# A change to a kernel

A Trainium2 kernel in raw Bass. Each change is traced through the code before it is run; then its result is given, and at the end why.

## The inputs

From the reference program:

~~~python
kernel_name = 'mk_seq_preln_d1_jaxref_r4_48b1ac'
~~~

The reference program's inputs, by name, type and shape:

~~~text
L0_attn_q_x: float32 [16, 512, 256]
L0_attn_ln1_w: float32 [256]
L0_attn_ln1_b: float32 [256]
L0_attn_wq: float32 [256, 256]
L0_attn_bq: float32 [256]
L0_attn_wk: float32 [256, 256]
L0_attn_bk: float32 [256]
L0_attn_wv: float32 [256, 256]
L0_attn_bv: float32 [256]
L0_attn_wo: float32 [256, 256]
L0_attn_bo: float32 [256]
L0_attn_ln2_w: float32 [256]
L0_attn_ln2_b: float32 [256]
L0_attn_fc_w: float32 [256, 1024]
L0_attn_fc_b: float32 [1024]
L0_attn_proj_w: float32 [1024, 256]
L0_attn_proj_b: float32 [256]
L0_ffn_gate_w: float32 [8, 256]
L0_ffn_w_up: float32 [8, 768, 256]
L0_ffn_w_down: float32 [8, 256, 384]
L0_ffn_sg_gate: float32 [384, 256]
L0_ffn_sg_up: float32 [384, 256]
L0_ffn_sg_down: float32 [256, 384]
~~~

## The kernel

This version passes the check below. Parts that the changes do not touch are left out, as marked.

~~~python
from contextlib import ExitStack
import concourse.bass as bass
from concourse import mybir
FP32 = mybir.dt.float32
BF16 = mybir.dt.bfloat16
INT32 = mybir.dt.int32
UINT32 = mybir.dt.uint32
ALU = mybir.AluOpType
ACT = mybir.ActivationFunctionType
AX = mybir.AxisListType
P = 128
TOKENS = 16 * 512
D = 256
KC = D // P
HEADS = 16
HD = D // HEADS
MLP = 4 * D
FCH = MLP // P
EXPERTS = 8
HALF = 384
HCH = HALF // P
TPB = 4
BLOCK = TPB * P
BLOCKS = TOKENS // BLOCK
EPS = 1e-5
REGION = TOKENS + P
SORTED_TILES = 2 * TOKENS // P + EXPERTS - 1
SPARE_TILES = EXPERTS
ROW = D + 4
C_TOK, C_W0, C_W1, C_E0 = D, D + 1, D + 2, D + 3
EXW = KC * 2 * HALF + HCH * D
POOL_TILE = 3
DVE_HEADS = 12
POOL_HEADS = HEADS - DVE_HEADS
ORDER = (POOL_TILE, 0, 1, 2)
POOL_STEPS, DVE_STEPS = 23, 82
HE = HD + 1
def build(nc, x, wqkv, b_tok, ln1w, ln1b, ln2w, ln2b, wo, fc_w, fc_b, proj_w, gate_w, sg_up, sg_down,
          experts, out):
    ctx = ExitStack()
    with ctx:
        def sb(name, shape, dt=FP32):
            return ctx.enter_context(nc.sbuf_tensor(name, shape, dt))
        def sem(name):
            return ctx.enter_context(nc.semaphore(name))
        x_blk = x.rearrange("(b t p) d -> b p t d", t=TPB, p=P)
        out_blk = out[0:TOKENS, :].rearrange("(b t p) d -> b p t d", t=TPB, p=P)
        rows_sorted = nc.dram_tensor("rows_sorted", [EXPERTS * REGION + SPARE_TILES * P, ROW], FP32,
# ... lines 49 to 70 left out
        fqk_pool = sb("fqk_pool", [P, 2, HEADS, HD])
        prod = sb("prod", [P, HEADS * HE * HD])
        prod_pool = sb("prod_pool", [P, HEADS * HE * HD])
        qkv = [sb(f"qkv{j}", [P, HEADS, HE]) for j in range(2)]
# ... lines 75 to 108 left out
        slot_w = sb("slot_w", [P, 2, TPB, EXPERTS])
        slot = sb("slot", [P, 2 * TPB], INT32)
        tok = sb("tok", [P, TPB])
        pad_row = sb("pad_row", [P, ROW])
        pad_at = sb("pad_at", [P, EXPERTS], INT32)
        iota_p = sb("iota_p", [P, 1])
        def carver(buffer):
            used = [0]
            def piece(n):
                used[0] += n
                assert used[0] <= buffer.shape[1]
                return buffer[:, used[0] - n:used[0]]
            return piece
        piece, piece_pool = carver(prod), carver(prod_pool)
        xg = [piece(ROW) for _ in range(2)]
        xgT = [piece(D) for _ in range(2)]
        hg = piece(HALF)
        hact = piece(HALF)
        hgT = [piece(HALF) for _ in range(2)]
        tab_e = piece(SORTED_TILES)
        tab_ei = piece(SORTED_TILES).bitcast(INT32)
        tab_row = piece(SORTED_TILES).bitcast(INT32)
        tiles_f = piece(EXPERTS)
        tiles_to = piece(EXPERTS)
        cnt_i = piece(EXPERTS).bitcast(INT32)
        w_row = [piece(1) for _ in range(2)]
        tok_i = [piece(1).bitcast(INT32) for _ in range(2)]
        w_tmp = piece(2)
        meta = piece(ROW - D)
        yg = [piece_pool(D) for _ in range(2)]
        tab_first = piece_pool(SORTED_TILES)
        iota_k = piece_pool(SORTED_TILES)
        bias_hi = prod_pool[:, 0:5 * D // 2].bitcast(BF16)
        def bank(name):
            return ctx.enter_context(nc.psum_tensor(name, [P, 512], FP32))
        p_xT, p_q0, p_q1, p_core, p_b0, p_b1, p_b2, p_b3 = (
            bank(n) for n in ("p_xT", "p_q0", "p_q1", "p_core", "p_b0", "p_b1", "p_b2", "p_b3"))
        shared_bank = (p_b0, p_b2, p_b3)
        LOGITS, RANKS = 0, 2 * TPB * EXPERTS
        gate_bank, up_bank, y_bank = (p_q0, p_b0), (p_q1, p_b1), (p_b2, p_b3)
        weights_in = [sem(f"weights_in{j}") for j in range(3)]
        experts_in = sem("experts_in")
        pool_const = sem("pool_const")
        const_ready = sem("const_ready")
        tmp_ready = sem("tmp_ready")
        bias_ready = sem("bias_ready")
        xin_loaded = sem("xin_loaded")
        ln1_var = sem("ln1_var")
        ln1_std = sem("ln1_std")
        ln1_scale = sem("ln1_scale")
        xhat_ready = sem("xhat_ready")
        scale_ready = sem("scale_ready")
        xT_psum = sem("xT_psum")
        xnT_ready = sem("xnT_ready")
        qkv_psum = sem("qkv_psum")
        qkv_taken = sem("qkv_taken")
        feat_ready = sem("feat_ready")
        pool_v_used = sem("pool_v_used")
        pool_qkv = sem("pool_qkv")
        share_ready = sem("share_ready")
# ... lines 169 to 198 left out
        scattered = sem("scattered")
        up_psum = sem("up_psum")
        up_taken = sem("up_taken")
        shared_h = sem("shared_h")
        down_psum = sem("down_psum")
        out_ready = sem("out_ready")
        out_stored = sem("out_stored")
        dve_done = sem("dve_done")
        pool_done = sem("pool_done")
        init_stored = sem("init_stored")
        pads_at = sem("pads_at")
        pads_stored = sem("pads_stored")
        waits_passed = sem("waits_passed")
        tables_ready = sem("tables_ready")
        xg_loaded = [sem(f"xg_loaded{j}") for j in range(2)]
        xg_meta = sem("xg_meta")
        w_ready = sem("w_ready")
        gT_psum = sem("gT_psum")
        gT_ready = sem("gT_ready")
        gate_psum = sem("gate_psum")
        gu_psum = sem("gu_psum")
        g_act = sem("g_act")
        hg_ready = sem("hg_ready")
        hgT_psum = sem("hgT_psum")
        hgT_ready = sem("hgT_ready")
        y_psum = sem("y_psum")
        y_ready = sem("y_ready")
        added = sem("added")
        def wait(eng, s, value):
            if not isinstance(value, int) or value > 0:
                eng.wait_ge(s, value)
        def stand_alone(eng):
            eng.sem_inc(waits_passed, 1)
        class Chain:
            def __init__(self, eng, s):
                self.eng, self.s, self.base, self.n = eng, s, 0, 0
            def __call__(self, ins):
                self.later(ins)
                self.sync()
            def later(self, ins):
                self.n += 1
                ins.then_inc(self.s, 1)
                return self.n
            def reached(self, n):
                self.eng.wait_ge(self.s, self.base + n)
            def sync(self):
                self.eng.wait_ge(self.s, self.base + self.n)
            def enter(self, done, per_round):
                self.before, self.per_round = self.base + self.n, per_round
                self.base, self.n = self.before + done * per_round, 0
            def leave(self, rounds):
                assert self.n == self.per_round, f"{self.n} steps in a round"
                self.base, self.n = self.before + rounds * self.per_round, 0
        def announce(eng, ins, s, value):
            ins.then_inc(s, 1)
            eng.wait_ge(s, value)
        FIRST, LAST = 3, BLOCKS
        block = ctx.enter_context(nc.Block())
        @block.sync
        def _(sp):
            sp.dma_start(xin[:], x_blk[0]).then_inc(xin_loaded, 16)
            for dst, src in ((wqkv_sb, wqkv), (ln_sb[:, 0, :], ln1w), (ln_sb[:, 1, :], ln1b),
                             (ln_sb[:, 2, :], ln2w), (ln_sb[:, 3, :], ln2b), (fcb_sb, fc_b)):
                sp.dma_start(dst[:] if dst in (wqkv_sb, fcb_sb) else dst, src).then_inc(weights_in[0], 16)
            sp.dma_start(prod[:, 0:5 * D], b_tok.to_broadcast([P, 5 * D])).then_inc(weights_in[0], 16)
            for dst, src in ((wo_sb, wo), (fc_sb, fc_w), (proj_sb, proj_w)):
                sp.dma_start(dst[:], src).then_inc(weights_in[1], 16)
            for dst, src in ((gate_sb, gate_w), (sgup_sb, sg_up), (sgdn_sb, sg_down)):
                sp.dma_start(dst[:], src).then_inc(weights_in[2], 16)
            sp.wait_ge(const_ready, 1)
            sp.dma_start(rows_sorted[EXPERTS * REGION:, :].rearrange("(j p) d -> p j d", p=P),
                         pad_row[:].unsqueeze(1).to_broadcast([P, SPARE_TILES, ROW])
                         ).then_inc(init_stored, 16)
            sp.dma_start(out[TOKENS:TOKENS + P, :], pad_row[:, 0:D]).then_inc(init_stored, 16)
            def body(c, core, stage_b, tail):
                if stage_b:
                    wait(sp, x1_read, c - 1)
                    sp.dma_start(xres[:], x_blk[bass.ds(c - 1, 1)].rearrange("b p t d -> p (b t) d")
                                 ).then_inc(xres_loaded, 16)
                if core and (not isinstance(c, int) or c < BLOCKS - 1):
                    wait(sp, xT_psum, 4 * (c + 1))
                    sp.dma_start(xin[:], x_blk[bass.ds(c + 1, 1)].rearrange("b p t d -> p (b t) d")
                                 ).then_inc(xin_loaded, 16)
                if isinstance(c, int) and c in (1, 2):
                    for e in range((c - 1) * EXPERTS // 2, c * EXPERTS // 2):
                        sp.dma_start(exp_sb[:, e, :], experts[e]).then_inc(experts_in, 16)
                if tail:
                    wait(sp, out_ready, c - 1)
                    sp.dma_start(out_blk[bass.ds(c - 2, 1)].rearrange("b p t d -> p (b t) d"), x1[:]
                                 ).then_inc(out_stored, 16)
            for c in range(FIRST):
                body(c, True, c >= 1, c >= 2)
            with sp.Fori(FIRST, LAST - 1) as c:
                body(c, True, True, True)
            body(BLOCKS - 1, True, True, True)
            body(BLOCKS, False, True, True)
            sp.wait_ge(pads_at, 1)
            for e in range(EXPERTS):
                row = sp.value_load(pad_at[0:1, e:e + 1], min_val=0, max_val=EXPERTS * REGION - P)
                sp.dma_start(rows_sorted[bass.ds(row, P), :], pad_row[:]).then_inc(pads_stored, 16)
            sp.wait_ge(tables_ready, 1)
            sp.wait_ge(init_stored, 32)
            sp.wait_ge(pads_stored, 16 * EXPERTS)
            sp.wait_ge(scattered, 16 * 2 * TPB * BLOCKS)
            def load(k, j):
                row = sp.value_load(tab_row[0:1, bass.ds(k, 1)], min_val=0,
                                    max_val=EXPERTS * REGION + (SPARE_TILES - 1) * P)
                wait(sp, gT_psum, k - 1)
                wait(sp, xg_meta, k - 1)
                sp.dma_start(xg[j], rows_sorted[bass.ds(row, P), :]).then_inc(xg_loaded[j], 16)
            load(0, 0)
            load(1, 1)
            body(BLOCKS + 1, False, False, True)
            with sp.Fori(1, SORTED_TILES // 2) as m:
                load(2 * m, 0)
                load(2 * m + 1, 1)
            load(SORTED_TILES - 1, 0)
            sp.wait_ge(out_stored, 16 * BLOCKS)
            sp.wait_ge(added, 16 * SORTED_TILES)
        @block.gpsimd
        def _(pool):
            g = nc.gpsimd
            done = Chain(pool, pool_done)
            done(g.memset(ident[:], 0.0))
            g.affine_select(out=ident[:], in_=ident[:], compare_op=ALU.not_equal, fill=1.0, base=0,
                            pattern=[[-1, P]], channel_multiplier=1).then_inc(pool_const, 1)
            done(g.memset(ones_bf[:], 1.0))
            g.affine_select(out=before_bf[:], in_=ones_bf[:], compare_op=ALU.is_gt, fill=0.0, base=0,
                            pattern=[[1, P]], channel_multiplier=-1).then_inc(pool_const, 1)
            done(g.memset(v_pool[:], 1.0))
            g.iota(iota_e[:], [[1, EXPERTS]], base=0, channel_multiplier=0,
                   allow_small_or_imprecise_dtypes=True).then_inc(pool_const, 1)
            g.iota(iota_r[:], [[REGION, EXPERTS]], base=0, channel_multiplier=0,
                   allow_small_or_imprecise_dtypes=True).then_inc(pool_const, 1)
            g.iota(tok[:], [[P, TPB]], base=-BLOCK, channel_multiplier=1,
                   allow_small_or_imprecise_dtypes=True).then_inc(pool_const, 1)
            g.iota(iota_p[:], [[0, 1]], base=0, channel_multiplier=1,
                   allow_small_or_imprecise_dtypes=True).then_inc(pool_const, 1)
            def halve_once(at, w, n):
                done(g.tensor_tensor(prod_pool[:, at:at + n * w], prod_pool[:, at:at + n * w],
                                     prod_pool[:, at + n * w:at + 2 * n * w], ALU.add))
            def halve(dst, at=0, first=8):
                w = dst.shape[-1]
                n = first
                while n > 1:
                    halve_once(at, w, n)
                    n //= 2
                return g.tensor_tensor(dst, prod_pool[:, at:at + w], prod_pool[:, at + w:at + 2 * w], ALU.add)
            def heads(c, u):
                wait(pool, share_ready, 3 * c + u)
                n = HD * POOL_HEADS * HE
                at = HEADS * HE * HD // 2
                done(g.tensor_tensor(
                    prod_pool[:, at:at + n].rearrange("p (d h e) -> p d h e", d=HD, e=HE),
                    fq[u % 2][:, DVE_HEADS:, :].rearrange("p h d -> p d h").unsqueeze(3)
                    .to_broadcast([P, HD, POOL_HEADS, HE]),
                    kvT_pool[:].rearrange("p e d -> p d e").unsqueeze(2)
                    .to_broadcast([P, HD, POOL_HEADS, HE]), ALU.mult))
                announce(pool, halve(qkv[u % 2][:, DVE_HEADS:, :].rearrange("p h e -> p (h e)"), at),
                         share_done, 3 * c + u)
            def scatter(c):
                wait(pool, slots_ready, c - 1)
                stand_alone(pool)
                done.later(g.tensor_scalar(tok[:], tok[:], float(BLOCK), None, ALU.add))
                done(g.tensor_copy(rows[:, :, C_E0], first2[:, 0, :]))
                stand_alone(pool)
                done(g.tensor_copy(rows[:, :, C_TOK], tok[:]))
                stand_alone(pool)
                for s in range(2):
                    for t in range(TPB):
                        pool.indirect_dma_start(
                            out=rows_sorted[:, :],
                            out_offset=bass.IndirectOffsetOnAxis(
                                ap=slot[:, s * TPB + t:s * TPB + t + 1], axis=0),
                            in_=rows[:, t, :], in_offset=None).then_inc(scattered, 16)
            def gate_shared(c):
                wait(pool, up_taken, 2 * HCH * (c - 1))
                announce(pool, g.tensor_tensor(sg_g, sg_g, sg_u, ALU.mult), shared_h, c - 1)
            def body(c, core, stage_b, tail):
                if tail and (core or stage_b):
                    gate_shared(c)
                if core:
                    wait(pool, feat_ready, 4 * c + 1)
                    done(g.tensor_tensor(
                        prod_pool[:].rearrange("p (h d e) -> p h d e", h=HEADS, d=HD),
                        fqk_pool[:, 1].unsqueeze(3).to_broadcast([P, HEADS, HD, HE]),
                        v_pool[:].unsqueeze(2).to_broadcast([P, HEADS, HD, HE]), ALU.mult))
                    halve_once(0, HD * HE, 8)
                    heads(c, 1)
                    announce(pool, halve(kv_pool[:].rearrange("p d e -> p (d e)"), first=4), pool_v_used, c + 1)
                if tail:
                    scatter(c)
                if stage_b:
                    wait(pool, xres_loaded, 16 * c)
                    wait(pool, ln2_var, c)
                    announce(pool, g.tensor_tensor(xres[:], xres[:], xmid[:], ALU.add), xsum_ready, c)
                if core:
                    heads(c, 2)
                    done(g.tensor_tensor(
                        prod_pool[:].rearrange("p (d h e) -> p d h e", d=HD, h=HEADS),
                        fqk_pool[:, 0].rearrange("p h d -> p d h").unsqueeze(3)
                        .to_broadcast([P, HD, HEADS, HE]),
                        kv_pool[:].unsqueeze(2).to_broadcast([P, HD, HEADS, HE]), ALU.mult))
                    announce(pool, halve(qkv_pool[:].rearrange("p h e -> p (h e)")), pool_qkv, c + 1)
                    heads(c, 3)
            for c in range(FIRST):
                body(c, True, c >= 1, c >= 2)
            with pool.Fori(FIRST, LAST) as c:
                done.enter(c - FIRST, POOL_STEPS)
                body(c, True, True, True)
                done.leave(LAST - FIRST)
            body(BLOCKS, False, True, True)
            g.iota(iota_k, [[1, SORTED_TILES]], base=0, channel_multiplier=0,
                   allow_small_or_imprecise_dtypes=True).then_inc(pool_const, 1)
            body(BLOCKS + 1, False, False, True)
            pool.wait_ge(out_stored, 16 * BLOCKS)
            pool.wait_ge(init_stored, 32)
            def add(k, j):
                pool.wait_ge(y_ready, k + 1)
                wait(pool, added, 16 * k)
                stand_alone(pool)
                pool.indirect_dma_start(out=out[:, :],
                                        out_offset=bass.IndirectOffsetOnAxis(ap=tok_i[j], axis=0),
                                        in_=yg[j], in_offset=None, compute_op=ALU.add).then_inc(added, 16)
            add(0, 0)
            add(1, 1)
            with pool.Fori(1, SORTED_TILES // 2) as m:
                add(2 * m, 0)
                add(2 * m + 1, 1)
            add(SORTED_TILES - 1, 0)
        @block.scalar
        def _(act):
            a = nc.scalar
            def take_x(c, u):
                n = 4 * c + u
                wait(act, xT_psum, n + 1)
                wait(act, qkv_psum, n - 1)
                for k in range(KC):
                    ins = a.activation(xnT[u % 2][:, k, :], p_xT[:, k * P:(k + 1) * P], ACT.Identity,
                                       bias=ln_sb[:, 1, k:k + 1], scale=ln_sb[:, 0, k:k + 1])
                ins.then_inc(xnT_ready, 1)
            def take_qkv(c, u):
                n = 4 * c + u
                wait(act, qkv_psum, n + 1)
                wait(act, feat_ready, n)
                a.activation(eqk[:], p_q0[:], ACT.Exp)
                a.activation(rqk[:], p_q0[:], ACT.Relu)
                v = p_q1[:, 0:D].rearrange("p (h e) -> p h e", h=HEADS)
                if u == 0:
                    wait(act, pool_v_used, c)
                    ins = a.activation(v_pool[:, :, 0:HD], v, ACT.Copy)
                else:
                    ins = a.activation(v_dve[u % 2][:].rearrange("p e h -> p h e"), v, ACT.Copy)
                ins.then_inc(qkv_taken, 1)
            def norm(dst, src, scales, ready):
                for t in range(TPB):
                    a.activation(dst(t), src(t), ACT.Identity, bias=scales[:, 1, t:t + 1],
                                 scale=scales[:, 0, t:t + 1]).then_inc(ready, 1)
            def norm_1(b):
                wait(act, ln1_scale, b + 1)
                norm(lambda t: xin[:, t, :], lambda t: xin[:, t, :], rs_a[:, 1:3], xhat_ready)
            def take_pair(c, banks, psum, ready):
                for k, bnk in enumerate(banks):
                    wait(act, psum, KC * (c - 1) + k + 1)
                    a.activation(bT[:, k, :], bnk[:], ACT.Copy).then_inc(ready, 1)
            def take_shared(c, parts):
                for n in parts:
                    wait(act, up_psum, 2 * HCH * (c - 1) + n + 1)
                    dst, func = ((sg_g, ACT.Silu), (sg_u, ACT.Copy))[n % 2]
                    a.activation(dst[:, n // 2, :], shared_bank[n % 3][:], func).then_inc(up_taken, 1)
            def table(func, at=1):
                a.activation(act_tmp[:, at:at + 1], act_tmp[:, 0:1], func)
            def body(c, core, stage_b, tail):
                more = core and (not isinstance(c, int) or c < BLOCKS - 1)
                if core:
                    take_x(c, 2)
# ... lines 475 to 527 left out
                if stage_b:
# ... lines 529 to 531 left out
                    take_shared(c, range(3, 2 * HCH))
            act.wait_ge(pool_const, 3)
            act.wait_ge(tmp_ready, 1)
            wait(act, ln1_var, 1)
            a.activation(sq_a[:], sq_a[:], ACT.Sqrt).then_inc(ln1_std, 1)
            norm_1(0)
            act.wait_ge(weights_in[0], 16 * 7)
            take_x(0, 0)
            take_x(0, 1)
            take_qkv(0, 0)
            take_qkv(0, 1)
            for c in range(FIRST):
                body(c, True, c >= 1, c >= 2)
            with act.Fori(FIRST, LAST - 1) as c:
                body(c, True, True, True)
            body(BLOCKS - 1, True, True, True)
            body(BLOCKS, False, True, True)
            def take_gT(k, j):
                act.wait_ge(gT_psum, k + 1)
                wait(act, gu_psum, k - 1)
                a.activation(xgT[j], p_xT[:, 0:D], ACT.Copy).then_inc(gT_ready, 1)
            def silu(k, j):
                act.wait_ge(gate_psum, k + 1)
                wait(act, hg_ready, k)
                a.activation(hact, gate_bank[j][:, 0:HALF], ACT.Silu).then_inc(g_act, 1)
            def weigh(k, j):
                act.wait_ge(y_psum, k + 1)
                wait(act, w_ready, k + 1)
                wait(act, added, 16 * (k - 1))
                a.activation(yg[j], y_bank[j][:, 0:D], ACT.Copy, scale=w_row[j]).then_inc(y_ready, 1)
            act.wait_ge(tables_ready, 1)
            take_gT(0, 0)
            silu(0, 0)
            take_gT(1, 1)
            def pair(k, j):
                silu(k, j)
                take_gT(k + 1, 1 - j)
                weigh(k - 1, 1 - j)
            pair(1, 1)
            pair(2, 0)
            with act.Fori(1, (SORTED_TILES - 3) // 2) as m:
                pair(2 * m + 1, 1)
                pair(2 * m + 2, 0)
            pair(SORTED_TILES - 2, 1)
            silu(SORTED_TILES - 1, 0)
            weigh(SORTED_TILES - 2, 1)
            weigh(SORTED_TILES - 1, 0)
        @block.vector
        def _(dve):
            v = nc.vector
            done = Chain(dve, dve_done)
            def stats(src, mv):
                for t in range(TPB):
                    done.later(v.bn_stats(st6[:, t, :], src(t)))
                averages(mv)
            def averages(mv):
                done.sync()
                stand_alone(dve)
                for t in range(TPB):
                    done.later(v.bn_aggr(mv[:, t, :], st6[:, t, :]))
                done.sync()
            def ln1_stats(b):
                wait(dve, xin_loaded, 16 * (b + 1))
                stats(lambda t: xin[:, t, :], mv_a)
                done.later(v.tensor_scalar(sq_a[:, 0, :], mv_a[:, :, 1], 1.0, EPS, ALU.mult, ALU.add))
                v.tensor_scalar(sq_a[:, 1, :], mv_a[:, :, 1], 1.0 + EPS, EPS * EPS,
                                              ALU.mult, ALU.add).then_inc(ln1_var, 1)
            def ln1_scales(b):
                wait(dve, ln1_std, b + 1)
                done(v.reciprocal(rs_a[:, 0:2], sq_a[:]))
                v.scalar_tensor_tensor(rs_a[:, 2, :], mv_a[:, :, 0], -1.0, rs_a[:, 1, :],
                                                     ALU.mult, ALU.mult).then_inc(ln1_scale, 1)
            def scales_b(std, scale, c):
                wait(dve, std, c)
                done(v.reciprocal(rs_b[:, 0], sq_b[:]))
                v.scalar_tensor_tensor(rs_b[:, 1, :], mv_b[:, :, 0], -1.0, rs_b[:, 0, :],
                                                     ALU.mult, ALU.mult).then_inc(scale, 1)
            def keep_scales(c):
                wait(dve, a_ready, TPB * c)
                done.later(v.tensor_copy(a_scale[:, 0, :], rs_a[:, 0, :]))
                v.scalar_tensor_tensor(a_scale[:, 1, :], mv_a[:, :, 0], -1.0, rs_a[:, 0, :],
                                                     ALU.mult, ALU.mult).then_inc(scale_ready, 1)
            def features(c, u):
                n = 4 * c + u
                wait(dve, qkv_taken, n + 1)
                if u == 0:
                    ins = v.scalar_tensor_tensor(fqk_pool[:].rearrange("p a h d -> p (a h d)"), eqk[:], 1.0,
                                                 rqk[:], ALU.min, ALU.add)
                else:
                    done.later(v.scalar_tensor_tensor(fq[u % 2][:].rearrange("p h d -> p (h d)"), eqk[:, 0:D], 1.0,
                                                      rqk[:, 0:D], ALU.min, ALU.add))
# ... lines 623 to 631 left out
            def kv_products(u):
                done.later(v.tensor_reduce(kvT[:, HD, :], fkT, AX.X, ALU.add))
                done.later(v.tensor_tensor(
                    prod[:, 0:HD * HD * HEADS].rearrange("p (e d h) -> p e d h", e=HD, d=HD),
                    fkT.unsqueeze(1).to_broadcast([P, HD, HD, HEADS]),
                    v_dve[u % 2][:].unsqueeze(2).to_broadcast([P, HD, HD, HEADS]), ALU.mult))
            def kv_sums(half):
                n = HD * HD // 2
                done.later(v.tensor_reduce(
                    p_core[:, kv_first + half * n:kv_first + (half + 1) * n],
                    prod[:, half * n * HEADS:(half + 1) * n * HEADS].rearrange("p (a h) -> p a h", h=HEADS),
                    AX.X, ALU.add))
            def share(c, u):
                done.sync()
                v.tensor_copy(kvT_pool[:], kvT).then_inc(share_ready, 1)
            def q_products(u):
                done.sync()
                n = DVE_HEADS
                done.later(v.tensor_tensor(
                    prod[:, 0:n * HE * HD].rearrange("p (h e d) -> p h e d", h=n, e=HE),
                    fq[u % 2][:, 0:n].unsqueeze(2).to_broadcast([P, n, HE, HD]),
                    kvT.unsqueeze(1).to_broadcast([P, n, HE, HD]), ALU.mult))
            def q_sums(u):
                done.sync()
                n = DVE_HEADS
                done.later(v.tensor_reduce(
                    qkv[u % 2][:, 0:n].rearrange("p h e -> p (h e)"),
                    prod[:, 0:n * HE * HD].rearrange("p (a d) -> p a d", d=HD), AX.X, ALU.add))
            def divide_1(src, i=0):
                return done.later(v.tensor_scalar(den[:, i], src[:, :, HD], 1e-6, None, ALU.add))
            def divide_2(first, i=0):
                done.reached(first)
                return done.later(v.reciprocal(den[:, i], den[:, i]))
            def divide_3(second, c, t, src, i=0):
                done.reached(second)
                return v.tensor_tensor(attn[:, t, :].rearrange("p (h e) -> p h e", h=HEADS),
                                       src[:, :, 0:HD], den[:, i].unsqueeze(2).to_broadcast([P, HEADS, HD]),
                                       ALU.mult)
            def divide_and_sum(c, u):
                done.sync()
                src = qkv[(u - 1) % 2]
                wait(dve, share_done, 3 * c + u - 1)
                wait(dve, attnT_psum, KC * c)
                first = divide_1(src)
                kv_sums(0)
                second = divide_2(first)
                kv_sums(1)
                done.later(divide_3(second, c, u - 2, src))
            def residual_1(c):
                wait(dve, a_ready, TPB * c)
                wait(dve, wo_psum, c)
                flat = xmid[:].rearrange("p t d -> p (t d)")
                for k, bnk in enumerate((p_b2, p_b3)):
                    done.later(v.tensor_tensor(flat[:, 512 * k:512 * k + 512],
                                               flat[:, 512 * k:512 * k + 512], bnk[:], ALU.add))
                done.sync()
                stats(lambda t: xmid[:, t, :], mv_b)
                v.tensor_scalar(sq_b[:], mv_b[:, :, 1], 1.0, EPS, ALU.mult, ALU.add).then_inc(ln2_var, 1)
            def residual_2(c):
                wait(dve, xsum_ready, c)
                wait(dve, out_stored, 16 * (c - 1))
                flat, res = (z[:].rearrange("p t d -> p (t d)") for z in (x1, xres))
                for k, bnk in enumerate((p_b0, p_b1)):
                    wait(dve, proj_psum, 2 * (c - 1) + k + 1)
                    done(v.tensor_tensor(flat[:, 512 * k:512 * k + 512],
                                         res[:, 512 * k:512 * k + 512], bnk[:], ALU.add))
                    for t in range(TPB // 2 * k, TPB // 2 * (k + 1)):
                        done.later(v.bn_stats(st6[:, t, :], x1[:, t, :]))
                averages(mv_b)
                v.tensor_scalar(sq_b[:], mv_b[:, :, 1], 1.0, EPS, ALU.mult, ALU.add).then_inc(x1_read, 1)
            def choose(c):
                wait(dve, logits_psum, c)
# ... lines 704 to 715 left out
                for s in range(2):
                    done.later(v.tensor_tensor(
                        onehot[:, s], iota_e[:].unsqueeze(1).to_broadcast([P, TPB, EXPERTS]),
                        first2[:, s, :].unsqueeze(2).to_broadcast([P, TPB, EXPERTS]), ALU.is_equal))
                done.sync()
                v.tensor_tensor(chosen[:], onehot[:, 0], onehot[:, 1], ALU.add).then_inc(chosen_ready, 1)
            def place(c):
# ... lines 723 to 728 left out
                done.later(v.tensor_tensor(
                    slot_w[:].rearrange("p s t e -> p s (t e)"),
                    onehot[:].rearrange("p s t e -> p s (t e)"),
                    rank[:].rearrange("p t e -> p (t e)").unsqueeze(1).to_broadcast([P, 2, n]), ALU.mult))
                v.tensor_tensor(free_row[:], free_row[:], p_b1[:, RANKS + n:RANKS + n + EXPERTS],
                                              ALU.add).then_inc(ranks_read, 1)
                done.sync()
                with nc.allow_low_precision(reason="row numbers are whole and below 2^24"):
                    done.later(v.tensor_reduce(slot[:], slot_w[:].rearrange("p s t e -> p (s t) e"),
                                               AX.X, ALU.add))
            def weights(c):
                wait(dve, gap_exp, c)
                done(v.tensor_scalar(gap[:], gap_e[:], 1.0, None, ALU.add))
                done(v.reciprocal(rows[:, :, C_W0], gap[:]))
                v.tensor_tensor(rows[:, :, C_W1], gap_e[:], rows[:, :, C_W0], ALU.mult).then_inc(slots_ready, 1)
            def finish(c):
                wait(dve, down_psum, c - 1)
                flat = x1[:].rearrange("p t d -> p (t d)")
                done.later(v.tensor_tensor(flat[:, 0:512], flat[:, 0:512], p_b0[:], ALU.add))
                v.tensor_tensor(flat[:, 512:1024], flat[:, 512:1024], p_b1[:], ALU.add).then_inc(out_ready, 1)
            def body(c, core, stage_b, tail):
                last = isinstance(c, int) and c >= BLOCKS - 1
                if core:
                    features(c, 1)
                    kv_products(1)
                    done.sync()
                    kv_sums(0)
                if stage_b:
                    residual_1(c)
                if core:
                    keep_scales(c)
                if stage_b:
                    scales_b(ln2_std, ln2_scale, c)
                if core:
                    if not last:
                        ln1_stats(c + 1)
                    kv_sums(1)
                    share(c, 1)
                    q_products(1)
                    if not last:
                        ln1_scales(c + 1)
                    q_sums(1)
                    features(c, 2)
                    kv_products(2)
                if tail:
                    finish(c)
                if core:
                    divide_and_sum(c, 2)
                    share(c, 2)
                    q_products(2)
                    q_sums(2)
                    features(c, 3)
                    kv_products(3)
                if stage_b:
                    residual_2(c)
                    scales_b(ln3_std, ln3_scale, c)
                if core:
                    divide_and_sum(c, 3)
                    share(c, 3)
                    q_products(3)
                if stage_b:
                    choose(c)
                if core:
                    if not last:
                        wait(dve, pool_qkv, c + 1)
                        features(c + 1, 0)
                    q_sums(3)
                    wait(dve, attnT_psum, KC * c)
                    wait(dve, pool_qkv, c + 1)
                    wait(dve, share_done, 3 * c + 3)
                    done.sync()
                    ones = [divide_1(src, i) for i, src in enumerate((qkv_pool, qkv[1]))]
                    twos = [divide_2(first, i) for i, first in enumerate(ones)]
                    done.later(divide_3(twos[0], c, POOL_TILE, qkv_pool, 0))
                    divide_3(twos[1], c, 2, qkv[1], 1).then_inc(attn_ready, 1)
                if stage_b:
                    place(c)
                    weights(c)
            dve.wait_ge(pool_const, 4)
            ln1_stats(0)
            announce(dve, v.memset(act_tmp[:], 0.0), tmp_ready, 1)
            ln1_scales(0)
            dve.wait_ge(weights_in[0], 16 * 7)
            dve.wait_ge(pool_const, 6)
            done(v.memset(bias_bf[:], 0.0))
            for lo, hi in ((0, 3 * D), (3 * D, 5 * D)):
                left, part, high = prod[:, lo:hi], prod[:, 5 * D + lo:5 * D + hi], bias_hi[:, lo:hi]
                for row in (0, 32, 64):
                    ins = v.tensor_copy(bias_bf[row:row + 1, lo:hi], left[row:row + 1, :])
# ... lines 818 to 822 left out
                if lo == 0:
                    announce(dve, ins, bias_ready, 1)
                else:
                    done(ins)
            done(v.tensor_copy(free_row[:], iota_r[:]))
            done(v.memset(pad_row[:, D:ROW], 0.0))
            done(v.tensor_scalar(pad_row[:, C_TOK:C_TOK + 1], iota_p[:], float(TOKENS), None, ALU.add))
            v.memset(pad_row[:, 0:D], 0.0).then_inc(const_ready, 1)
            features(0, 0)
            for c in range(FIRST):
                body(c, True, c >= 1, c >= 2)
            with dve.Fori(FIRST, LAST - 1) as c:
                done.enter(c - FIRST, DVE_STEPS)
                body(c, True, True, True)
                done.leave(LAST - 1 - FIRST)
            body(BLOCKS - 1, True, True, True)
            body(BLOCKS, False, True, True)
            announce(dve, v.tensor_scalar(pad_at[:], free_row[:], iota_p[:, 0:1], None, ALU.add), pads_at, 1)
            done(v.tensor_tensor(tiles_f, free_row[:], iota_r[:], ALU.subtract))
            done(v.tensor_scalar(cnt_i, tiles_f, float(P - 1), None, ALU.add))
            done(v.tensor_scalar(cnt_i, cnt_i, P.bit_length() - 1, None, ALU.arith_shift_right))
            done(v.tensor_copy(tiles_f, cnt_i))
            done(v.tensor_copy(tiles_to, tiles_f))
            for e in range(1, EXPERTS):
                done(v.tensor_tensor(tiles_to[:, e:e + 1], tiles_to[:, e:e + 1], tiles_to[:, e - 1:e], ALU.add))
            over = prod[:, 0:SORTED_TILES * EXPERTS].rearrange("p (k e) -> p k e", e=EXPERTS)
            wide = [P, SORTED_TILES, EXPERTS]
            dve.wait_ge(pool_const, 7)
            done(v.tensor_tensor(over, iota_k.unsqueeze(2).to_broadcast(wide),
                                 tiles_to.unsqueeze(1).to_broadcast(wide), ALU.is_ge))
            done(v.tensor_reduce(tab_e, over, AX.X, ALU.add))
            done(v.tensor_scalar(tab_ei, tab_e, float(EXPERTS - 1), None, ALU.min))
            done(v.tensor_tensor(over, over, tiles_f.unsqueeze(1).to_broadcast(wide), ALU.mult))
            done(v.tensor_reduce(tab_first, over, AX.X, ALU.add))
            done(v.tensor_tensor(tab_first, iota_k, tab_first, ALU.subtract))
            done(v.tensor_scalar(tab_first, tab_first, float(P), None, ALU.mult))
            v.scalar_tensor_tensor(tab_row, tab_e, float(REGION), tab_first, ALU.mult, ALU.add
                                   ).then_inc(tables_ready, 1)
            wait(dve, up_taken, 2 * HCH * BLOCKS)
            announce(dve, v.tensor_tensor(sg_g, sg_g, sg_u, ALU.mult), shared_h, BLOCKS)
            body(BLOCKS + 1, False, False, True)
            def keep_meta(k, j):
                dve.wait_ge(xg_loaded[j], 16 * (k // 2 + 1) if isinstance(k, int) else 8 * (k - j) + 16)
                announce(dve, v.tensor_copy(meta, xg[j][:, D:ROW]), xg_meta, k + 1)
            def meta_weights(k, j):
                wait(dve, added, 16 * (k - 1))
                tok_c, w0, w1, e0 = (meta[:, i - D:i - D + 1] for i in (C_TOK, C_W0, C_W1, C_E0))
                done.later(v.tensor_copy(tok_i[j], tok_c))
                done(v.tensor_tensor(w_tmp[:, 0:1], e0, tab_e[:, bass.ds(k, 1)], ALU.is_equal))
                done(v.scalar_tensor_tensor(w_tmp[:, 1:2], w_tmp[:, 0:1], 0.0, w1, ALU.is_equal, ALU.mult))
                announce(dve, v.scalar_tensor_tensor(w_row[j], w0, w_tmp[:, 0:1], w_tmp[:, 1:2],
                                                     ALU.mult, ALU.add), w_ready, k + 1)
            def gated(k, j):
                dve.wait_ge(g_act, k + 1)
                dve.wait_ge(gu_psum, k + 1)
                wait(dve, hgT_psum, k)
                announce(dve, v.tensor_tensor(hg, hact, up_bank[j][:, 0:HALF], ALU.mult), hg_ready, k + 1)
            def take_hT(k, j):
                dve.wait_ge(hgT_psum, k + 1)
                wait(dve, y_psum, k - 1)
                announce(dve, v.tensor_copy(hgT[j], p_core[:, 0:HALF]), hgT_ready, k + 1)
            def tile(k, j):
                keep_meta(k, j)
                gated(k, j)
                take_hT(k, j)
                meta_weights(k, j)
            tile(0, 0)
            tile(1, 1)
            with dve.Fori(1, SORTED_TILES // 2) as m:
                done.enter(m - 1, 6)
                tile(2 * m, 0)
                tile(2 * m + 1, 1)
                done.leave(SORTED_TILES // 2 - 1)
            tile(SORTED_TILES - 1, 0)
        @block.tensor
        def _(pe):
            t_ = nc.tensor
            def project_x(c, u, part):
                n = 4 * c + u
                if part == "T":
# ... lines 903 to 907 left out
                    ins.then_inc(xT_psum, 1)
                else:
                    wait(pe, xnT_ready, n + 1)
                    wait(pe, qkv_taken, n)
                    parts = ((p_q0, 0, 512), (p_q1, 512, 768))
                    for bnk, lo, hi in parts:
                        for k in range(KC):
                            t_.matmul(bnk[:, 0:hi - lo], xnT[u % 2][:, k, :], wqkv_sb[:, k, lo:hi],
                                      start=k == 0, stop=False)
                    if isinstance(n, int) and n == 0:
                        pe.wait_ge(bias_ready, 1)
                    for bnk, lo, hi in parts:
                        ins = t_.matmul(bnk[:, 0:hi - lo], ones_bf[:], bias_bf[:, lo:hi],
                                        start=False, stop=True)
                    ins.then_inc(qkv_psum, 1)
            def transpose_block(src, banks, ready, tile_ready=None):
                for t in range(TPB):
                    if tile_ready:
                        tile_ready(t)
                    for k, bnk in enumerate(banks):
                        ins = t_.transpose(bnk[:, t * P:(t + 1) * P], src[:, t, k * P:(k + 1) * P], ident[:])
                        if t == TPB - 1:
                            ins.then_inc(ready, 1)
            def to_tokens(src, chunks, w, banks, bias_at, ready, at_last_chunk=None, between=None,
                          per_bank=False):
                for t in range(TPB):
# ... lines 934 to 936 left out
                    for k in range(chunks):
                        if t == 0 and k == chunks - 1 and at_last_chunk:
                            at_last_chunk()
                        ins = t_.matmul(o, src[:, k, t * P:(t + 1) * P], w[:, k, :], start=k == 0,
                                        stop=bias_at is None and k == chunks - 1)
                    if bias_at is not None:
                        ins = t_.matmul(o, ones_bf[:], bias_bf[:, bias_at:bias_at + D], start=False, stop=True)
                    if t % 2 == 1 and (t == TPB - 1 or per_bank):
                        ins.then_inc(ready, 1)
            def body(c, core, stage_b, tail):
                more = core and (not isinstance(c, int) or c < BLOCKS - 1)
                if core:
                    project_x(c, 2, "T")
# ... lines 950 to 956 left out
                if stage_b:
                    if isinstance(c, int) and c == 1:
                        pe.wait_ge(const_ready, 1)
                        pe.wait_ge(weights_in[1], 16 * 3)
# ... lines 961 to 967 left out
                if tail:
                    wait(pe, shared_h, c - 1)
                    if not stage_b:
                        wait(pe, ranks_read, c - 1)
                    to_tokens(sg_g, HCH, sgdn_sb, (p_b0, p_b1), None, down_psum)
                if stage_b:
                    transpose_block(hnorm, (p_b2, p_b3), hT_psum,
# ... lines 975 to 977 left out
                if stage_b:
# ... lines 979 to 991 left out
                    to_tokens(hid, FCH, proj_sb, (p_b0, p_b1), 4 * D, proj_psum,
                              at_last_chunk=lambda: wait(pe, gelu_ready, FCH * c),
                              between=(lambda u: project_x(c + 1, u, "T")) if more else None,
                              per_bank=True)
                elif more:
# ... lines 997 to 1021 left out
            def ranks(c):
                wait(pe, chosen_ready, c)
                for t in range(TPB + 1):
                    o = p_b1[:, RANKS + t * EXPERTS:RANKS + (t + 1) * EXPERTS]
                    for s in range(t):
                        ins = t_.matmul(o, ones_bf[:], chosen[:, s, :], start=s == 0, stop=s == TPB - 1)
                    if t < TPB:
                        t_.matmul(o, before_bf[:], chosen[:, t, :], start=t == 0, stop=True)
                ins.then_inc(ranks_psum, 1)
            pe.wait_ge(pool_const, 6)
            pe.wait_ge(weights_in[0], 16 * 7)
            project_x(0, 0, "T")
# ... lines 1034 to 1036 left out
            for c in range(FIRST):
                body(c, True, c >= 1, c >= 2)
            with pe.Fori(FIRST, LAST - 1) as c:
                body(c, True, True, True)
            body(BLOCKS - 1, True, True, True)
            body(BLOCKS, False, True, True)
            body(BLOCKS + 1, False, False, True)
            def expert(k):
                return pe.value_load(tab_ei[0:1, bass.ds(k, 1)], min_val=0, max_val=EXPERTS - 1)
            def exp_w(e, lo, hi):
                return exp_sb[:, bass.ds(e, 1), lo:hi].rearrange("p a n -> p (a n)")
            def gT(k, j):
                pe.wait_ge(xg_loaded[j], 16 * (k // 2 + 1) if isinstance(k, int) else 8 * (k - j) + 16)
                wait(pe, gT_ready, k)
                for c in range(KC):
                    ins = t_.transpose(p_xT[:, c * P:(c + 1) * P], xg[j][:, c * P:(c + 1) * P], ident[:])
                ins.then_inc(gT_psum, 1)
            def gate_up(k, j, e):
                pe.wait_ge(gT_ready, k + 1)
                wait(pe, hg_ready, k - 1)
                for bnk, lo, ready in ((gate_bank[j], 0, gate_psum), (up_bank[j], HALF, gu_psum)):
                    for c in range(KC):
                        at = c * 2 * HALF + lo
                        ins = t_.matmul(bnk[:, 0:HALF], xgT[j][:, c * P:(c + 1) * P],
                                        exp_w(e, at, at + HALF), start=c == 0, stop=c == KC - 1)
                    ins.then_inc(ready, 1)
            def hT(k, j):
                pe.wait_ge(hg_ready, k + 1)
                wait(pe, hgT_ready, k)
                for c in range(HCH):
                    ins = t_.transpose(p_core[:, c * P:(c + 1) * P], hg[:, c * P:(c + 1) * P], ident[:])
                ins.then_inc(hgT_psum, 1)
            def down(k, j, e):
                pe.wait_ge(hgT_ready, k + 1)
                wait(pe, y_ready, k - 1)
                for c in range(HCH):
                    at = KC * 2 * HALF + c * D
                    ins = t_.matmul(y_bank[j][:, 0:D], hgT[j][:, c * P:(c + 1) * P], exp_w(e, at, at + D),
                                    start=c == 0, stop=c == HCH - 1)
                ins.then_inc(y_psum, 1)
            pe.wait_ge(tables_ready, 1)
            pe.wait_ge(experts_in, 16 * EXPERTS)
            gT(0, 0)
# ... lines 1080 to 1083 left out
            def step(k, j):
                gT(k + 1, 1 - j)
                down(k - 1, 1 - j, expert(k - 1))
                e = expert(k + 1)
                hT(k, j)
                gate_up(k + 1, 1 - j, e)
# ... lines 1090 to 1099 left out
def kernel(**inputs):
# ... lines 1101 to 1103 left out
    def get(name):
        return np.asarray(inputs["L0_" + name])
    def rows_of(w):
        return w.reshape(-1, P, w.shape[-1]).transpose(1, 0, 2)
# ... lines 1108 to 1131 left out
    for name, a in arrays.items():
        feeds[f"in_{name}"] = np.ascontiguousarray(a)
        args.append(nc.dram_tensor(f"in_{name}", list(a.shape), mybir.dt.from_np(a.dtype),
                                   kind="ExternalInput").ap())
    args.append(nc.dram_tensor("out_rows", [TOKENS + P, D], FP32, kind="ExternalOutput").ap())
# ... lines 1137 to 1140 left out
~~~

## The check

Each version is built for the chip and then run in the instruction-level simulator with its race detector on. The run must end, and the outputs must be finite and agree with the reference within bounds. A version can fail by a data race, a semaphore race, a deadlock, NaN or inf, wrong values, a read of memory that it has not written, or a refusal by the build. The simulator fills memory that was never written with NaN and refuses most reads of bytes that still belong to an earlier tile.

## Change 1, to the kernel above

~~~diff
--- before.py
+++ after.py
@@ -138,6 +138,8 @@
         yg = [piece_pool(D) for _ in range(2)]
         tab_first = piece_pool(SORTED_TILES)
         iota_k = piece_pool(SORTED_TILES)
+        iota_w = piece_pool(SORTED_TILES + 1)
+        tab_wait = piece_pool(SORTED_TILES + 1).bitcast(INT32)
         bias_hi = prod_pool[:, 0:5 * D // 2].bitcast(BF16)
         def bank(name):
             return ctx.enter_context(nc.psum_tensor(name, [P, 512], FP32))
@@ -223,7 +225,7 @@
         hgT_ready = sem("hgT_ready")
         y_psum = sem("y_psum")
         y_ready = sem("y_ready")
-        added = sem("added")
+        added = [sem(f"added{j}") for j in range(2)]
         def wait(eng, s, value):
             if not isinstance(value, int) or value > 0:
                 eng.wait_ge(s, value)
@@ -314,7 +316,8 @@
                 load(2 * m + 1, 1)
             load(SORTED_TILES - 1, 0)
             sp.wait_ge(out_stored, 16 * BLOCKS)
-            sp.wait_ge(added, 16 * SORTED_TILES)
+            for j in range(2):
+                sp.wait_ge(added[j], 16 * ((SORTED_TILES + 1 - j) // 2))
         @block.gpsimd
         def _(pool):
             g = nc.gpsimd
@@ -410,19 +413,30 @@
             body(BLOCKS, False, True, True)
             g.iota(iota_k, [[1, SORTED_TILES]], base=0, channel_multiplier=0,
                    allow_small_or_imprecise_dtypes=True).then_inc(pool_const, 1)
+            g.iota(iota_w, [[16, (SORTED_TILES + 1) // 2], [16, 2]], base=0, channel_multiplier=0,
+                   allow_small_or_imprecise_dtypes=True).then_inc(pool_const, 1)
             body(BLOCKS + 1, False, False, True)
             pool.wait_ge(out_stored, 16 * BLOCKS)
             pool.wait_ge(init_stored, 32)
+            pool.wait_ge(tables_ready, 1)
             def add(k, j):
+                if isinstance(k, int):
+                    before = 16 * ((k + 1) // 2)
+                else:
+                    before = pool.value_load(tab_wait[0:1, bass.ds(k, 1)], min_val=16,
+                                             max_val=8 * (SORTED_TILES + 1))
                 pool.wait_ge(y_ready, k + 1)
-                wait(pool, added, 16 * k)
+                wait(pool, added[j], 16 * (k // 2) if isinstance(k, int) else 8 * (k - j))
+                wait(pool, added[1 - j], before)
                 stand_alone(pool)
                 pool.indirect_dma_start(out=out[:, :],
                                         out_offset=bass.IndirectOffsetOnAxis(ap=tok_i[j], axis=0),
-                                        in_=yg[j], in_offset=None, compute_op=ALU.add).then_inc(added, 16)
+                                        in_=yg[j], in_offset=None, compute_op=ALU.add).then_inc(added[j], 16)
             add(0, 0)
             add(1, 1)
-            with pool.Fori(1, SORTED_TILES // 2) as m:
+            add(2, 0)
+            add(3, 1)
+            with pool.Fori(2, SORTED_TILES // 2) as m:
                 add(2 * m, 0)
                 add(2 * m + 1, 1)
             add(SORTED_TILES - 1, 0)
@@ -557,7 +571,7 @@
             def weigh(k, j):
                 act.wait_ge(y_psum, k + 1)
                 wait(act, w_ready, k + 1)
-                wait(act, added, 16 * (k - 1))
+                wait(act, added[j], 16 * (k // 2) if isinstance(k, int) else 8 * (k - j))
                 a.activation(yg[j], y_bank[j][:, 0:D], ACT.Copy, scale=w_row[j]).then_inc(y_ready, 1)
             act.wait_ge(tables_ready, 1)
             take_gT(0, 0)
@@ -847,7 +861,7 @@
                 done(v.tensor_tensor(tiles_to[:, e:e + 1], tiles_to[:, e:e + 1], tiles_to[:, e - 1:e], ALU.add))
             over = prod[:, 0:SORTED_TILES * EXPERTS].rearrange("p (k e) -> p k e", e=EXPERTS)
             wide = [P, SORTED_TILES, EXPERTS]
-            dve.wait_ge(pool_const, 7)
+            dve.wait_ge(pool_const, 8)
             done(v.tensor_tensor(over, iota_k.unsqueeze(2).to_broadcast(wide),
                                  tiles_to.unsqueeze(1).to_broadcast(wide), ALU.is_ge))
             done(v.tensor_reduce(tab_e, over, AX.X, ALU.add))
@@ -856,6 +870,11 @@
             done(v.tensor_reduce(tab_first, over, AX.X, ALU.add))
             done(v.tensor_tensor(tab_first, iota_k, tab_first, ALU.subtract))
             done(v.tensor_scalar(tab_first, tab_first, float(P), None, ALU.mult))
+            same = prod[:, SORTED_TILES * EXPERTS:SORTED_TILES * (EXPERTS + 1)]
+            done(v.memset(same[:, 0:1], 0.0))
+            done(v.tensor_tensor(same[:, 1:], tab_e[:, 1:], tab_e[:, :SORTED_TILES - 1], ALU.is_equal))
+            done(v.scalar_tensor_tensor(tab_wait[:, 0:SORTED_TILES], same, -16.0, iota_w[:, 0:SORTED_TILES],
+                                        ALU.mult, ALU.add))
             v.scalar_tensor_tensor(tab_row, tab_e, float(REGION), tab_first, ALU.mult, ALU.add
                                    ).then_inc(tables_ready, 1)
             wait(dve, up_taken, 2 * HCH * BLOCKS)
@@ -865,7 +884,7 @@
                 dve.wait_ge(xg_loaded[j], 16 * (k // 2 + 1) if isinstance(k, int) else 8 * (k - j) + 16)
                 announce(dve, v.tensor_copy(meta, xg[j][:, D:ROW]), xg_meta, k + 1)
             def meta_weights(k, j):
-                wait(dve, added, 16 * (k - 1))
+                wait(dve, added[j], 16 * (k // 2) if isinstance(k, int) else 8 * (k - j))
                 tok_c, w0, w1, e0 = (meta[:, i - D:i - D + 1] for i in (C_TOK, C_W0, C_W1, C_E0))
                 done.later(v.tensor_copy(tok_i[j], tok_c))
                 done(v.tensor_tensor(w_tmp[:, 0:1], e0, tab_e[:, bass.ds(k, 1)], ALU.is_equal))
~~~

### Trace

1. Hunks in order.
 - Buffers: `iota_w` and `tab_wait` (136 columns each) are carved from `prod_pool`, `tab_wait` viewed as INT32.
 - Semaphores: the single `added` becomes `added[0]`, `added[1]`.
 - sync tail: waits for `added[j]` at `16*((SORTED_TILES+1-j)//2)`.
 - gpsimd: a second iota raises `pool_const` to 8, there is a new `tables_ready` wait, `add` loads a threshold from `tab_wait`, and tiles 2 and 3 are peeled.
 - scalar: `weigh` waits on `added[j]`.
 - vector: `pool_const` wait is 8; `same` (columns of `prod`) and `tab_wait` are computed before `tab_row`.
 - vector: `meta_weights` waits on `added[j]`.

2. Space and aliasing. `SORTED_TILES` = 2·8192/128 + 7 = 135. `prod_pool` has 16·17·16 = 4352 columns; the pieces use 512 + 135 + 135 + 136 + 136 = 1054, so `assert used[0] <= buffer.shape[1]` holds. `bias_hi` covers the first 640 columns, but is used only in the vector setup. Pool's own products in `prod_pool` end with `heads(c, 3)` of c = 15, whose result is announced and waited for. The iotas come after `body(BLOCKS, False, ...)`, which has no core part. No overlap in time remains.

3. `same` is `prod[:, 1080:1215]`. The pieces of `prod` run xg 0–520, xgT to 1032, hg to 1416, hact to 1800, hgT to 2568, then `tab_e`. So `same` lies inside `hg`, clear of `over` (0–1080) and of `tab_e`. `hg` is first written by `gated`, later on the same engine, and each `done(...)` has been waited for by then. Column 0 is written by `memset`, columns 1–134 by the comparison, before the read.

4. Does `tab_wait` exist before Pool reads it? `iota_w` ends with the eighth `pool_const` increment (ident, before_bf, iota_e, iota_r, tok, iota_p, iota_k, iota_w), and `dve.wait_ge(pool_const, 8)` demands all eight. `done(v.scalar_tensor_tensor(tab_wait...` is waited for before the instruction that increments `tables_ready`, and `pool.wait_ge(tables_ready, 1)` precedes the loads. Could that new wait close a cycle? Pool issues the iotas and `body(BLOCKS + 1...)` first, and the vector table code needs nothing from Pool after the iotas. No cycle shows.

5. Thresholds. The iota gives 16i + 16b for k = 2i + b: k = 4 gives 32, k = 5 gives 48, k = 133 gives 1072, k = 134 gives 1072. These equal `16*((k+1)//2)`, all opposite-parity tiles below k. With `same` = 1 the value drops by 16, excusing exactly tile k−1. The smallest loaded is 32−16 = 16 at k = 4, matching `min_val=16`; the largest is 1072 against `max_val` 1088. Own parity: k = 4 waits `8*4` = 32, tiles 0 and 2. The loop covers m = 2..66, tiles 4..133, then 134 statically. The tail waits 16·68 and 16·67: 68 even and 67 odd tiles.

6. Can a wait be met by the wrong increments? Each `added[j]` has one DMA in flight: `add(k, j)` first waits for all earlier tiles of its parity. With `same` = 1 the reduced threshold was already reached when add(k−1) passed its own-parity wait. The Trainium skill's DMA page warns that two DMAs in flight on one semaphore can fill each other's count; splitting by parity avoids that.

7. Slot reuse. `yg[j]` is rewritten by `weigh(k, j)` after `added[j]` reaches 16·(k//2), so tile k−2 has landed. `tok_i[j]` and `w_row[j]` are rewritten by `meta_weights(k)` under the same wait. The weigh read of `w_row[j]` for k−2 precedes `y_ready`, then that add. All closed.

8. Operands: the iota writes a flat [P, 136] slice from a 68×2 pattern, 136 elements either way. `tab_wait` as an INT32 output of scalar_tensor_tensor has the form of `tab_row`. A register wait and `value_load` are forms used elsewhere. The chain's loop base starts from the current count, and a round still has 2·3 = 6 steps.

9. Which rows may two overlapping adds share? If `tab_e[k] == tab_e[k-1]` for a real expert, each token occurs once there: `chosen` adds two one-hots, with the selecting lines in `choose` left out. Pads fill only an expert's last tile, since `pad_at` begins at `free_row` and the tile count rounds up. Hence tiles k−1 and k of one real expert name distinct out rows: k−1 holds no pads.

10. Now the spare tiles. `tab_e` counts the `tiles_to` values not above k, so past the last real tile it is 8; only `tab_ei` is clamped to 7, and `same` compares the unclamped `tab_e`. Two adjacent spare tiles therefore give 8 == 8 and `same` = 1. Their rows come from `rows_sorted[EXPERTS * REGION:, :]`, filled by sync with `pad_row` broadcast over `SPARE_TILES`. `pad_row[:, C_TOK]` is `iota_p + TOKENS`, identical in every spare tile. So both adds accumulate into out rows 8192..8319.

11. How many spares are there? The counts sum to 16384 = 128·128, and the real tiles number 128 plus the total padding over 128, between 128 and 135. With eight roughly random remainders the extra is about four, leaving about three spares. Two or more is very likely, though the draw is not printed.

12. Does anything else order add(k−1) and add(k) for spares, say k = 133 and 134? add(134) is static, with `before` = 16·67, so it waits for 133. For 132 and 133, `tab_wait[133]` = 1056, covering even tiles only through 130. `added[1]` covers 131. `y_ready` 134 comes from `weigh(133)`, which waits `added[1]` through 131 and `w_ready`, itself behind `added[1]`. None includes add(132). The pair 132/133 is unordered when tile 132 is spare (three or more spares); with two spares (133, 134) the static wait orders them.

13. Correcting step 11: a racing pair needs both tiles spare with the later one at most 133, hence at least three spares. That is likely rather than certain. On issue order as a guard, the DMA page of the Trainium skill says DMAs through the same engine are unordered and that an accumulate beside another access of the same bytes needs the earlier semaphore. Values would survive: spare rows are zero with weight 0, and rows from 8192 are padding.

14. Weighing: the table, thresholds, slot reuse and semaphores close. The one open access is the read-modify-write of out rows 8192..8319 by consecutive spare tiles. The old full wait `16 * k` ordered it; the new threshold excuses it. The race detector is expected to report two indirect accumulates on the same DRAM rows, provided the drawn counts leave three spares and the detector resolves indirect rows.

Verdict before the run: it fails with a data race (chance of passing: 33 in 100).

### Result

The version failed with a data race.

~~~text
RaceCondition: Single-core race (core 0)
READ(out_rows) without proper synchronization with prior op WRITE(out_rows) that updates added1 to 1056, but this READ only waited on added1 >= 1040. Both are SDMA packets (numbered per (queue, engine) ring, over the whole run, in the order their producers registered them): prior is packet #259 on SWDGE queue 0 (qPoolDynamic) engine 0; current is packet #260 on SWDGE queue 0 (qPoolDynamic) engine 0: same ring (engine 0), but no packet from #259 up to (not including) #260 carries DMB, and a bit on the later packet itself orders nothing before it. Remedy: DMB on the earlier packet (or one betwee [cut]
Prior Instruction I-900 :  PL DMACopy out=[dt.float32@out_rows_set:[[256, 8320], [1, 256]]] in=[dt.float32@prod_pool_set+256:[[4352, 128], [1, 256]], dt.int32@prod_set+3000:[[4352, 128], [1, 1]], R[Pool_last_index_898]] queue=qPoolDynamic mode=Copy oob_is_err=True cce_op=AluOpType.add single_packet=False ant_dge_precooked=False  update:S[added1]+=16
Current Instruction I-876 :  PL DMACopy out=[dt.float32@out_rows_set:[[256, 8320], [1, 256]]] in=[dt.float32@prod_pool_set:[[4352, 128], [1, 256]], dt.int32@prod_set+2999:[[4352, 128], [1, 1]], R[Pool_last_index_874]] queue=qPoolDynamic mode=Copy oob_is_err=True cce_op=AluOpType.add single_packet=False ant_dge_precooked=False  update:S[added0]+=16
~~~

## Trying a fix

Step 10 found it; steps 12 and 13 give the missing order. `added1` reaching 1056 is tile 131's add; waiting only for 1040 = 16·66 − 16 is tile 132's. Both are spares sharing pad rows, excused by `same`. One repair is to keep `same` at 0 for spares.

~~~diff
--- before.py
+++ after.py
@@ -873,5 +873,6 @@
             same = prod[:, SORTED_TILES * EXPERTS:SORTED_TILES * (EXPERTS + 1)]
             done(v.memset(same[:, 0:1], 0.0))
-            done(v.tensor_tensor(same[:, 1:], tab_e[:, 1:], tab_e[:, :SORTED_TILES - 1], ALU.is_equal))
+            done(v.scalar_tensor_tensor(same[:, 1:], tab_e[:, :SORTED_TILES - 1], float(EXPERTS - 1),
+                                        tab_e[:, 1:], ALU.min, ALU.is_equal))
             done(v.scalar_tensor_tensor(tab_wait[:, 0:SORTED_TILES], same, -16.0, iota_w[:, 0:SORTED_TILES],
                                         ALU.mult, ALU.add))
~~~

Clamping only the previous tile's `tab_e` to 7 leaves real pairs unchanged and can never equal a spare's 8, so tile 132 waits for 1056 and tile 133 for 1072, within the bounds. No space or step count changes. The risks are `is_equal` as the second operation and a fault hidden in the last tiles; the run already reached tile 132 with other pairs excused, so a pass is expected. Chance of passing: 89 in 100.

The patched version passed the check.

The run bears the cause out: only the value of `same` for a spare that follows a spare has changed, and the race is gone. Keeping it at 0 is one repair; what the rule asks is that adds to the same rows be ordered. The passing check does not show which real pairs overlapped, and the patched version was not run on a chip. The patch cures the fault in place, with no instruction added. It gives up only the overlap between neighbouring spare tiles, which was the race, and keeps the overlap of neighbouring tiles of one real expert. The printed code shows no second place to mend.

## Why change 1 failed

Two accumulating DMAs may overlap only if their rows differ. The Trainium skill's DMA page has the rule: an accumulate reads its destination and writes it later, so another access of the same bytes needs the earlier semaphore. Before the change, `wait(pool, added, 16 * k)` gave that order to every pair, spares included.

On a chip (not run) the overlap is real, but by the code spare rows have zero data and zero weight, so a lost add loses zero.

The trace in hindsight. Step 10 decided it, and step 12 followed it to the missing wait. Its example was 132 and 133; the reported pair is one tile earlier and falls under the condition of step 13, at least three spares. Step 11 estimated about three; the reported pair implies at least four. Step 9 rests on left-out lines of `choose`; the patched version still excuses neighbours of one real expert, and it passes. Step 14 left open whether the detector resolves indirect rows; a pair on the same rows was flagged in the failing version, and the patched version passes with real pairs still excused, which fits a detector that tells rows apart.

To carry over. When a wait between accumulating DMAs is skipped because two tiles carry the same group index, check the filler tiles too: an index past the last real group also compares equal, while its rows may be identical rather than distinct.
